# A change to a kernel

A Trainium2 kernel in raw Bass. Each change is traced through the code before it is run; then its result is given, and at the end why.

## The inputs

From the reference program:

~~~python
kernel_name = 'mk_gnn_preln_d2_gnn_r16_14cde9'
~~~

The reference program's inputs, by name, type and shape:

~~~text
x: float32 [3125, 256]
src: int32 [103125]
dst: int32 [103125]
edge_type_16: int32 [103125]
L0_gnn_W1: float32 [256, 256]
L0_gnn_b1: float32 [256]
L0_gnn_W2: float32 [256, 256]
L0_gnn_b2: float32 [256]
L0_gnn_W3: float32 [256, 256]
L0_gnn_b3: float32 [256]
L1_gnn_relvectors: float32 [16, 256]
L1_gnn_w_ih: float32 [768, 256]
L1_gnn_w_hh: float32 [768, 256]
L1_gnn_b_ih: float32 [768]
L1_gnn_b_hh: float32 [768]
~~~

## The kernel

This version passes the check below. Parts that the changes do not touch are left out, as marked.

~~~python
from contextlib import ExitStack
import concourse.bass as bass
from concourse import mybir
ALU = mybir.AluOpType
ACT = mybir.ActivationFunctionType
AX_X = mybir.AxisListType.X
F32, F16, I32 = mybir.dt.float32, mybir.dt.float16, mybir.dt.int32
RADD = bass.bass_isa.ReduceOp.add
RMAX = bass.bass_isa.ReduceOp.max
P = 128
EPS = 1e-5
BANK = 512
SUPER = 2 * P
WINDOW = 12
BATCH = 4
SMALL = 8
REL_ROW = 64
RING = 6
EARLY = 5
FIRST_EARLY = 131
EARLY_RATE = 1.85
AGG_RING = 3
LOADS = 16
class Stream:
    def __init__(self, ctx, nc, name, by=1):
        self.sem, self.by, self.n = ctx.enter_context(nc.semaphore(name)), by, 0
    def mark(self, instruction):
        instruction.then_inc(self.sem, self.by)
        self.n += self.by
        return self.sem, self.n
    @property
    def last(self):
        return self.sem, self.n
def wait(engine, *marks):
    for sem, value in marks:
        engine.wait_ge(sem, value)
def program(nc, x, src, dst, rel, convs, relvec, w_ih_t, w_hh_t, b_ih, b_hh, x1_dram, table_dram, out):
    N, D = x.shape
    E = src.shape[0]
    R = relvec.shape[0]
    T = -(-N // P)
    TAIL = N - (T - 1) * P
    NS = -(-E // SUPER)
    Q = -(-NS // P)
    FULL = E // SUPER
    LEFT = E - FULL * SUPER
    KEYS = T * WINDOW
    CW = N + WINDOW - 1
    HALVES = D // P
    G = 3 * D
    CHUNK = BANK
    NC = -(-N // CHUNK)
    assert BATCH < RING < 2 * BATCH and D == 2 * P and FULL == NS - 1 and 2 * LEFT >= SUPER and TAIL <= REL_ROW - 11 and R <= 16 and NS > 7
    SP, PE, DVE, ACTE, POOL = nc.sync, nc.tensor, nc.vector, nc.scalar, nc.gpsimd
    def rows(t):
        return P if t < T - 1 else TAIL
    with ExitStack() as ctx:
        def sb(name, shape, dt):
            return ctx.enter_context(nc.sbuf_tensor(name, shape, dt))
        def stream(name, by=1):
            return Stream(ctx, nc, name, by)
        count = sb("count", [P, T, CW], F16)
        node_a = sb("node_a", [P, T, 2, D], F16)
        node_b = sb("node_b", [P, T, 2, D], F16)
# ... lines 65 to 87 left out
        def early(n, dt=F32):
            words = flat[:, at[0]:at[0] + 2 * n]
            at[0] += 2 * n
            return words.bitcast(dt)
# ... lines 92 to 102 left out
        ASIDE = CW // 2 - CW // 2 % 2 - 68
        def aside(t, n, first=0):
            return count[:, t, ASIDE + first:ASIDE + first + n]
        assert ASIDE > 128 * (WINDOW - 1) and ASIDE + 4 * NS <= CW
        rank_is = [aside(6 + w // 2, 2 * NS, 2 * NS * (w % 2)) for w in range(WINDOW)]
        low_of = [aside(12 + q, WINDOW * P).rearrange("p (w k) -> p w k", w=WINDOW) for q in range(Q)]
# ... lines 109 to 118 left out
        def piece(of, n, dt=F16):
            size = n if dt == F16 else 2 * n
            words = of[:, at_a[0]:at_a[0] + size]
            at_a[0] += size
            return words if dt == F16 else words.bitcast(dt)
        def while_counting(n, dt=F16):
            return piece(flat_b, n, dt)
# ... lines 126 to 134 left out
        ps = ctx.enter_context(nc.psum_tensor("ps", [P, 8, BANK], F32))
        pe, dve, act, pool = stream("pe_done"), stream("dve_done"), stream("act_done"), stream("pool_done")
        def dma(name, engine, to, of, **kw):
            return stream(name, 16).mark(engine.dma_start(to, of, **kw))
# ... lines 139 to 170 left out
        x_in = [dma(f"x_in{g}", SP, h1[:, g * 6:g * 6 + 6, :],
                    x[g * 6 * P:(g * 6 + 6) * P, :].rearrange("(t p) d -> p t d", p=P)) for g in range((T - 1) // 6)]
        x_tail = dma("x_tail", SP, h1[0:TAIL, T - 1, :], x[(T - 1) * P:N, :])
        weights_in = [dma(f"w{i}_in", SP, weight[i][:, :, :], convs[i][0].rearrange("(f p) d -> p f d", p=P))
                      for i in range(2)]
# ... lines 176 to 210 left out
        def settled(c):
            return -(-(c + 1) * CHUNK * FULL // N) + 3 + c
# ... lines 213 to 241 left out
        for bank, (row, ready) in enumerate(((low_r, low_done), (rank_r, rank_done), (key_r, key_done), (rel_r, rel_done))):
            wait(PE, ready, dve.last if bank == 0 else ready)
            half_bank = ps[:, bank, :].bitcast(F16).rearrange("p (j s) -> p j s", j=2)
            for j in range(2):
# ... lines 246 to 259 left out
        def root_steps(src_ap, dst_ap, tmp):
            done = []
            def root():
                wait(ACTE, dve.last)
                done.append(act.mark(ACTE.activation(tmp[0], src_ap, ACT.Sqrt)))
            def on_dve(instruction):
                def step():
                    wait(DVE, done[-1])
                    done.append(dve.mark(instruction()))
                return step
            return [root,
                    on_dve(lambda: DVE.reciprocal(tmp[1], tmp[0])),
                    on_dve(lambda: DVE.tensor_tensor(tmp[2], tmp[1], tmp[1], ALU.mult)),
                    on_dve(lambda: DVE.tensor_tensor(tmp[2], tmp[2], src_ap, ALU.mult)),
                    on_dve(lambda: DVE.tensor_scalar(tmp[2], tmp[2], -0.5, 1.5, ALU.mult, ALU.add)),
                    on_dve(lambda: DVE.tensor_tensor(dst_ap, tmp[1], tmp[2], ALU.mult))]
        def inverse_root(src_ap, dst_ap, tmp):
            for step in root_steps(src_ap, dst_ap, tmp):
                step()
            wait(DVE, dve.last)
        def norm_x():
            used, ready = [None, None], {}
            def x_tile_of(t):
                return h1[0:rows(t), t, :]
            def total(t):
                m, k = rows(t), t % 2
                wait(ACTE, x_in[t // 6] if t < T - 1 else x_tail)
                if used[k]:
                    wait(ACTE, used[k])
                used[k] = act.mark(ACTE.activation(scaled[k][0:m, :], x_tile_of(t), ACT.Copy,
                                                   accum_out=newt[0:m, 0, t:t + 1]))
            def mean():
                wait(DVE, *used)
                ready["mean"] = dve.mark(DVE.tensor_scalar(negmr[:, :], newt[:, 0, :], -1.0 / D, None, ALU.mult))
            def squares(t):
                m, k = rows(t), t % 2
                wait(ACTE, used[k], ready["mean"])
                used[k] = act.mark(ACTE.activation(scaled[k][0:m, :], x_tile_of(t), ACT.Square, bias=negmr[0:m, t:t + 1],
                                                   accum_out=newt[0:m, 2, t:t + 1]))
            def variance():
                wait(DVE, *used)
                dve.mark(DVE.tensor_scalar(newt[:, 3, :], newt[:, 2, :], 1.0 / D, EPS, ALU.mult, ALU.add))
            def mean_over_deviation():
                wait(DVE, dve.last)
                ready["norm"] = dve.mark(DVE.tensor_tensor(negmr[:, :], negmr[:, :], rstd[:, :], ALU.mult))
            return ([lambda t=t: total(t) for t in range(T)], mean, [lambda t=t: squares(t) for t in range(T)],
                    [variance, *root_steps(newt[:, 3, :], rstd[:, :], [newt[:, i, :] for i in range(3)]),
                     mean_over_deviation])
        def residual_tile(t, b, done, streams, x_read):
            m, k = rows(t), t % 2
            x_loads, x1_stores = streams
            if k in x_read:
                wait(SP, *x_read[k])
            x_here = x_loads[k].mark(SP.dma_start(xt[k][0:m, :], x[t * P:t * P + m, :]))
            wait(DVE, done, dve.last)
            product_read = dve.mark(DVE.scalar_tensor_tensor(
                out=work[k][0:m, :], in0=ps[0:m, b, 0:D], scalar=dinv[0:m, t:t + 1], in1=bias[2][0:m, :],
# ... lines 317 to 331 left out
        def gru_setup(tag, x1_stored, order):
# ... lines 333 to 341 left out
            AHEAD = len(x1_tile)
# ... lines 343 to 346 left out
            def load_x1(i):
                t = order[i]
                return x1_loads[i % AHEAD].mark(SP.dma_start(x1_tile[i % AHEAD][0:rows(t), :],
                                                             x1_dram[t * P:t * P + rows(t), :]))
            x1_here = {i: load_x1(i) for i in range(AHEAD)}
            w_gru_in = [dma(tag + "w_ih_in", SP, w_ih_sb, w_ih_t.rearrange("(f p) g -> p f g", p=P)),
                        dma(tag + "w_hh_in", SP, w_hh_sb, w_hh_t.rearrange("(f p) g -> p f g", p=P))]
            def spread(v):
                return v.rearrange("(p d) -> p d", p=1).to_broadcast([P, v.shape[0]])
            b_gru_in = [dma(tag + "b_rz_in", SP, bias_rz, spread(b_ih[0:2 * D])), dma(tag + "b_rz2_in", SP, bias_rz2, spread(b_hh[0:2 * D])),
                        dma(tag + "b_in_in", SP, bias_in, spread(b_ih[2 * D:G])), dma(tag + "b_hn_in", SP, bias_hn, spread(b_hh[2 * D:G]))]
            norms_here = dve.last
            H_BANK, RZ_BANK, N_BANK = 3, (4, 5), (6, 7)
            h_here, h_turned, n_done, n_sum, z_read, result, kept = {}, {}, {}, {}, {}, {}, {}
            bias_here = []
            def make_h(i):
                t, k = order[i], i % AHEAD
                m = rows(t)
                wait(ACTE, x1_here[i], norms_here)
                if i >= AHEAD:
                    wait(ACTE, kept[i - AHEAD])
                h_here[i] = act.mark(ACTE.activation(h_tile[k][0:m, :], x1_tile[k][0:m, :], ACT.Relu,
                                                     bias=negmr[0:m, t:t + 1], scale=rstd[0:m, t:t + 1]))
# ... lines 370 to 382 left out
            def gru_tile(i, sums, halves):
# ... lines 384 to 397 left out
                for n, (l, w, f) in enumerate([(sums[f], w_ih_sb, f) for f in range(HALVES)] +
                                              [(hs[f], w_hh_sb, f) for f in range(HALVES)]):
                    done = PE.matmul(ps[0:m, rz, 0:2 * D], l, w[:, f, 0:2 * D], start=(n == 0), stop=(n == 2 * HALVES - 1))
                rz_done = pe.mark(done)
                for col, ls, w in ((0, sums, w_ih_sb), (D, hs, w_hh_sb)):
                    for f in range(HALVES):
                        done = PE.matmul(ps[0:m, nn, col:col + D], ls[f], w[:, f, 2 * D:G], start=(f == 0),
                                         stop=(f == HALVES - 1))
                n_done[i] = pe.mark(done)
                if i + 1 < T:
                    turn_h(i + 1)
# ... lines 409 to 440 left out
        with nc.If(verdict_reg == 0):
            def window(s):
                return ps[:, s % RING, 0:KEYS].rearrange("p (t w) -> p t w", w=WINDOW)
            why = "the verdict above: every start is a destination, 0 to N - 1"
            first = {}
            def load_starts(engine, kind, s):
                if s % LOADS == 0:
                    n = min(LOADS, NS - s)
                    first[kind] = nc.values_load_multi_w_load_instructions(
                        starts[:, s:s + n], engines=[kind], min_val=0, max_val=N - 1,
                        skip_runtime_bounds_check_because=why)[1]
                return first[kind][s % LOADS]
# ... lines 453 to 458 left out
            def one_hot(to, keys, s0, n, width):
                iota = iota2[:, 0:2 * width].rearrange("p (k j) -> p k j", j=2).unsqueeze(1).to_broadcast([P, n, width, 2])
                key = keys.rearrange("p (s j) -> p s j", j=2)[:, s0:s0 + n, :].unsqueeze(2).to_broadcast([P, n, width, 2])
                return dve.mark(DVE.tensor_tensor(to[:, 0:n, :, :], iota, key, ALU.is_equal))
            def add_first(s):
                start = load_starts(DVE, mybir.EngineType.DVE, s)
                wait(DVE, product[s], written[s])
                if s:
                    wait(DVE, added[s - 1])
                column = count[:, :, bass.ds(start, 1)]
                added[s] = dve.mark(DVE.tensor_tensor(column, column, window(s)[:, :, 0:1], ALU.add))
            def write_rest(s):
                start = load_starts(ACTE, mybir.EngineType.Activation, s)
                wait(ACTE, product[s])
                if s:
                    wait(ACTE, written[s - 1])
                to = count[:, :, 1:CW][:, :, bass.ds(start, WINDOW - 1)]
                written[s] = act.mark(ACTE.activation(to, window(s)[:, :, 1:WINDOW], ACT.Copy))
            SCALE1 = float(2 ** 11)
            step_diag = CW + P
            def loops(op, first=0, end=T):
                full = min(end, T - 1)
                start = first * step_diag
                diagonal = flat[:, start:start + (full - first) * step_diag].rearrange("p (t c) -> p t c", c=step_diag)[:, :, 0:P]
                done = dve.mark(DVE.tensor_tensor(diagonal, diagonal,
                                                  ident16[:, :].unsqueeze(1).to_broadcast([P, full - first, P]), op))
                if end == T:
                    tail = count[0:TAIL, T - 1, (T - 1) * P:N]
                    done = dve.mark(DVE.tensor_tensor(tail, tail, ident16[0:TAIL, 0:TAIL], op))
                return done
            beside = {}
            def at_superblock(s, step):
                beside.setdefault(s, []).append(step)
            def lanes(q):
                return min(P, NS - q * P)
            CNT, HIST = ps[:, 6, 0:WINDOW * Q], ps[:, 7, 0:T]
            seen = {}
            def rank_is_step(w):
                seen[w] = dve.mark(DVE.tensor_scalar(rank_is[w], rank_k, float(w), None, ALU.is_equal))
            def count_step(w):
                wait(PE, seen[w], seen["clear"])
                for q in range(Q):
                    for j in range(2):
                        last = PE.matmul(ps[0:lanes(q), 6, w * Q + q:w * Q + q + 1],
                                         rank_is[w].rearrange("p (s j) -> p s j", j=2)[:, q * P:q * P + lanes(q), j],
                                         ones16[:, :], start=(j == 0), stop=(j == 1))
                seen["counts"] = pe.mark(last)
            def nodes_step():
                wait(DVE, made_w)
                wait(DVE, dve.mark(DVE.tensor_tensor(node_i, steps_w, first_node.unsqueeze(1).to_broadcast([P, WINDOW, Q]), ALU.add)))
                dve.mark(DVE.tensor_scalar(low_i, node_i, P - 1, None, ALU.bitwise_and))
                wait(DVE, dve.mark(DVE.tensor_scalar(high_i, node_i, 7, None, ALU.arith_shift_right)))
                dve.mark(DVE.tensor_copy(low_h, low_i))
                seen["nodes"] = dve.mark(DVE.tensor_copy(high_h, high_i))
            def tile_numbers(n):
                return iota2.rearrange("p (k j) -> p k j", j=2)[:, 0:n, 0]
            def low_of_step(q):
                wait(DVE, seen["nodes"])
                dve.mark(DVE.tensor_tensor(low_of[q], tile_numbers(P).unsqueeze(1).to_broadcast([P, WINDOW, P]),
                                           low_h[:, :, q].unsqueeze(2).to_broadcast([P, WINDOW, P]), ALU.is_equal))
            high_flat = high_of.rearrange("p w q k -> p (w q) k")
            def high_of_step():
                wait(DVE, seen["nodes"])
                seen["high"] = dve.mark(DVE.tensor_tensor(
                    high_flat, tile_numbers(T).unsqueeze(1).to_broadcast([P, WINDOW * Q, T]),
                    high_h.rearrange("p w q -> p (w q)").unsqueeze(2).to_broadcast([P, WINDOW * Q, T]), ALU.is_equal))
            def times_counts_step():
                wait(DVE, seen["counts"], seen["high"])
                seen["weighted"] = dve.mark(DVE.tensor_tensor(high_flat, high_flat,
                                                              CNT.unsqueeze(2).to_broadcast([P, WINDOW * Q, T]), ALU.mult))
            def histogram_step():
                wait(PE, seen["weighted"])
                for w in range(WINDOW):
                    for q in range(Q):
                        last = PE.matmul(HIST, low_of[q][0:lanes(q), w, :], high_of[0:lanes(q), w, q, :],
                                         start=(w == 0 and q == 0), stop=(w == WINDOW - 1 and q == Q - 1))
                seen["degrees"] = pe.mark(last)
            def degree_step():
                wait(DVE, seen["degrees"])
                dve.mark(DVE.tensor_scalar(degree[:, 3, :], HIST, 1.0, None, ALU.add))
            spare = [agg[:, f, h * D:(h + 1) * D] for f in range(HALVES) for h in range(2)] + [n[:, :] for n in scaled]
            table, shaped, turned_high = {}, {}, {}
            def table_factors():
                wait(DVE, dve.last)
                wait(DVE, dve.mark(DVE.tensor_scalar(dscale[:, :], dinv[:, :], SCALE1, None, ALU.mult)))
                dve.mark(DVE.tensor_tensor(newt[:, 0, :], rstd[:, :], dscale[:, :], ALU.mult))
                seen["factors"] = dve.mark(DVE.tensor_tensor(newt[:, 1, :], negmr[:, :], dscale[:, :], ALU.mult))
            def shape_step(t):
                m = rows(t)
                wait(ACTE, seen["factors"])
                if t >= len(spare):
                    wait(ACTE, table[t - len(spare)])
                elif t >= 4:
                    wait(ACTE, seen["squares"])
                shaped[t] = act.mark(ACTE.activation(spare[t % len(spare)][0:m, :], h1[0:m, t, :], ACT.Relu,
                                                     bias=newt[0:m, 1, t:t + 1], scale=newt[0:m, 0, t:t + 1]))
            def high_step(t):
                m = rows(t)
                wait(ACTE, shaped[t])
                turned_high[t] = act.mark(ACTE.activation(node_a[0:m, t, 0, :], spare[t % len(spare)][0:m, :], ACT.Copy))
            def low_step(t):
                m = rows(t)
                wait(DVE, turned_high[t])
                table[t] = dve.mark(DVE.tensor_tensor(node_a[0:m, t, 1, :], spare[t % len(spare)][0:m, :],
                                                      node_a[0:m, t, 0, :], ALU.subtract))
            behind = 2 * BATCH
# ... lines 565 to 569 left out
            def clear_step():
                seen["clear"] = dve.mark(DVE.memset(CNT, 0.0))
            at_superblock(0, clear_step)
            for w in range(WINDOW):
                at_superblock(w, lambda w=w: rank_is_step(w))
                at_superblock(w + 2, lambda w=w: count_step(w))
            at_superblock(WINDOW, nodes_step)
            for q in range(Q):
                at_superblock(WINDOW + 1 + q, lambda q=q: low_of_step(q))
            at_superblock(WINDOW + 1 + Q, high_of_step)
            at_superblock(WINDOW + 2 + Q + behind, times_counts_step)
# ... lines 581 to 583 left out
            for i, step in enumerate(root_steps(degree[:, 3, :], dinv[:, :], [degree[:, i, :] for i in range(3)])):
                at_superblock(s + (behind + i if i else 0), step)
            for t in range(T):
                at_superblock(t, totals[t])
# ... lines 588 to 591 left out
            s += T + behind
            at_superblock(s, lambda: seen.update(squares=act.last))
            at_superblock(s, factors[0])
            at_superblock(s, factors[1])
# ... lines 596 to 598 left out
            for t in range(T):
                at_superblock(s + 2 * t, lambda t=t: shape_step(t))
                at_superblock(s + 2 * t + 1, lambda t=t: high_step(t))
                at_superblock(s + 2 * t + behind + 3, lambda t=t: low_step(t))
            early_out = [stream(f"early_out{f}", 16) for f in range(HALVES)]
            flat_dram = table_dram.rearrange("n d -> (n d)")
            def early_dram(c):
                size = P * HALVES * CHUNK
                return flat_dram[c * size:(c + 1) * size].rearrange("(p f k) -> p f k", f=HALVES, k=CHUNK)
            looped, early_free = {}, {}
            def early_loops(c):
                wait(DVE, written[settled(c) - 1], added[settled(c) - 1])
                looped[c] = loops(ALU.add, c * CHUNK // P, (c + 1) * CHUNK // P)
            for c in range(EARLY):
                at_superblock(settled(c) + behind, lambda c=c: early_loops(c))
                assert settled(c) + behind < FIRST_EARLY + c * 4 * T / EARLY_RATE
            assert FIRST_EARLY + EARLY * 4 * T / EARLY_RATE < NS
            def early_products():
                for c in range(EARLY):
                    wait(PE, looped[c], written[settled(c) - 1], added[settled(c) - 1])
                    for f in range(HALVES):
                        if c:
                            wait(PE, early_free[f])
                        for t in range(T):
                            k = rows(t)
                            if c == 0 and f == 0:
                                wait(PE, table[t], *([seen["degrees"], degrees_read[0]] if t == 0 else []))
                            for part in range(2):
                                last = PE.matmul(ps[:, 6 + f, :], node_a[0:k, t, part, f * P:(f + 1) * P],
                                                 count[0:k, t, c * CHUNK:(c + 1) * CHUNK],
                                                 start=(t == 0 and part == 0), stop=(t == T - 1 and part == 1))
                                if t == T - 1 and part == 1:
                                    summed = pe.mark(last)
                                    wait(ACTE, summed, *([early_out[f].last] if c else [table[T - 1]]))
                                    early_free[f] = act.mark(ACTE.activation(agg[:, f, :], ps[:, 6 + f, :], ACT.Copy,
                                                                             scale=1.0 / SCALE1))
# ... lines 635 to 639 left out
            degrees_read = []
            at_superblock(FIRST_EARLY - 1, lambda: degrees_read.append(dve.last))
            batches = -(-NS // BATCH)
            for b in range(batches + 2):
# ... lines 644 to 647 left out
                made_here = []
                if b < batches:
                    k, half = b % 2, BATCH // 2
                    if s0 % SMALL == 0:
                        g, m = s0 // SMALL, min(SMALL, NS - s0)
                        made_here.append(lambda: one_hot(rel_hot[g % 2], rel_k, s0, m, R))
                        if b == 0:
                            one_hot(rank_hot[0], rank_k, 0, SMALL, WINDOW)
                    elif s0 + BATCH < NS:
                        g, m = (s0 + BATCH) // SMALL, min(SMALL, NS - s0 - BATCH)
                        made_here.append(lambda: one_hot(rank_hot[g % 2], rank_k, s0 + BATCH, m, WINDOW))
                    made_here.append(lambda: one_hot(low_hot[k], low_k, s0, n, P))
                    for i0 in range(0, n, half):
                        made_here.append(lambda i0=i0: hot.update(dict.fromkeys(
                            range(s0 + i0, s0 + i0 + half),
                            one_hot(key_hot[k][:, i0:, :, :], key_k, s0 + i0, min(half, n - i0), KEYS))))
                    if b >= 2:
                        wait(DVE, batch_used[b - 2])
                while adds or made_here:
                    if made_here and len(made_here) >= len(adds):
                        made_here.pop(0)()
                    if adds:
                        add_first(adds.pop(0))
                    elif made_here:
                        made_here.pop(0)()
                if b < batches:
                    for s in range(s0, s0 + n):
                        i, g = s - s0, s // SMALL
                        wait(PE, hot[s])
                        if s >= RING:
                            wait(PE, written[s - RING], added[s - RING])
                        for j in range(2):
                            PE.matmul(ps[:, s % RING, 0:KEYS], low_hot[b % 2][:, i, :, j], key_hot[b % 2][:, i, :, j],
                                      start=(j == 0), stop=False, skip_group_check=True)
                            last = PE.matmul(ps[REL_ROW:REL_ROW + R, s % RING, (T - 1) * WINDOW:KEYS],
                                             rel_hot[g % 2][:, s % SMALL, :, j], rank_hot[g % 2][:, s % SMALL, :, j],
                                             start=False, stop=(j == 1), skip_group_check=True)
                        product[s] = pe.mark(last)
                        batch_used[b] = pe.last
                        write_rest(s)
                        for step in beside.pop(s, []):
                            step()
                        while issued < (s - FIRST_EARLY + 1) * EARLY_RATE:
                            next(products, None)
                            issued += 1
            assert not beside and next(products, "over") == "over"
            wait(PE, written[NS - 1], added[NS - 1])
            wait(DVE, written[NS - 1], added[NS - 1])
            with_loops = loops(ALU.add, EARLY * CHUNK // P)
            wait(SP, pe.last, written[NS - 1], added[NS - 1], *[o.last for o in early_out])
            early_here = {c: dma(f"early_in{c}", SP,
                                 flat_b[:, c * 2 * HALVES * CHUNK:(c + 1) * 2 * HALVES * CHUNK].bitcast(F32)
                                 .rearrange("p (f k) -> p f k", f=HALVES), early_dram(c)) for c in range(EARLY)}
            wait(PE, with_loops)
            state = {"agg": 0, "w": 0}
            agg_free, w_free = {}, {}
            def scale_step():
                absw = [agg[:, i, :].rearrange("p (f d) -> p f d", f=HALVES) for i in range(2)]
                wait(ACTE, *weights_in, *biases_in, rel_in, *[o.last for o in early_out])
                for i in range(2):
                    act.mark(ACTE.activation(absw[i], weight[i][:, :, :], ACT.Abs))
                    act.mark(ACTE.activation(scaled[i][:, :], bias[i][:, :], ACT.Abs))
                wait(PE, act.mark(ACTE.activation(work[1][REL_ROW:REL_ROW + R, :], work[0][REL_ROW:REL_ROW + R, :], ACT.Abs)))
                for i in range(2):
                    for f in range(HALVES):
                        summed = pe.mark(PE.matmul(ps[:, 6 + i, 0:D], column_ones, absw[i][:, f, :], start=(f == 0),
                                                   stop=(f == HALVES - 1)))
                wait(DVE, summed)
                for i in range(2):
                    w_free[6 + i] = dve.mark(DVE.tensor_reduce(fours[:, i:i + 1], ps[:, 6 + i, 0:D], AX_X, ALU.max))
                    dve.mark(DVE.tensor_reduce(fours[:, 2 + i:3 + i], scaled[i][:, :], AX_X, ALU.max))
                relmaxed = dve.mark(DVE.tensor_reduce(bounds[REL_ROW:REL_ROW + R, 7:8], work[1][REL_ROW:REL_ROW + R, :], AX_X, ALU.max))
                wait(POOL, relmaxed)
                reduced = pool.mark(POOL.partition_all_reduce(fours[:, 4:5], bounds[:, 7:8], P, RMAX))
                wait(DVE, dve.last, reduced)
                TOP = 16.0
                wait(DVE, dve.mark(DVE.scalar_tensor_tensor(out=bounds[:, 0:1], in0=fours[:, 0:1], scalar=TOP, in1=fours[:, 2:3],
                                                            op0=ALU.mult, op1=ALU.add)))
                wait(DVE, dve.mark(DVE.scalar_tensor_tensor(out=bounds[:, 1:2], in0=fours[:, 1:2], scalar=bounds[:, 0:1],
                                                            in1=fours[:, 3:4], op0=ALU.mult, op1=ALU.add)))
                dve.mark(DVE.tensor_scalar(bounds[:, 2:3], fours[:, 4:5], TOP, None, ALU.max))
                wait(DVE, dve.last)
                dve.mark(DVE.tensor_scalar(bounds[:, 0:2], bounds[:, 0:2], 1.0, None, ALU.max))
                wait(DVE, dve.last)
                one = 1 << 23
                wait(DVE, dve.mark(DVE.tensor_scalar(bounds[:, 4:7].bitcast(I32), bounds[:, 0:3].bitcast(I32), 0x7F800000, None,
                                                     ALU.bitwise_and)))
                dve.mark(DVE.tensor_scalar(scales[:, 0:3].bitcast(I32), bounds[:, 4:7].bitcast(I32), -1.0, float((2 * 127 + 14) * one),
                                           ALU.mult, ALU.add))
                scales_in = dve.mark(DVE.tensor_scalar(scales[:, 3:6].bitcast(I32), bounds[:, 4:7].bitcast(I32), float(-14 * one), None,
                                                       ALU.add))
                seen["scales"] = scales_in
                return scales_in
            chunks = [0, NC - 1, *range(1, NC - 1)]
            order = [t for c in chunks for t in range(c * CHUNK // P, min((c + 1) * CHUNK // P, T))]
            def sum_edges(nodes, table, c, f, tail_rows, between):
                cols = min(CHUNK, N - c * CHUNK)
                b = state["agg"] % AGG_RING
                state["agg"] += 1
                if b in agg_free:
                    wait(PE, agg_free[b])
                ready_first = [t for t in order if t != T - 1] if c == chunks[0] and f == 0 else range(T - 1)
                for n, t in enumerate([*ready_first, T - 1]):
                    k = P if t < T - 1 else tail_rows
                    if c == chunks[0] and f == 0:
                        wait(PE, table[t])
                    for part in range(2):
                        last = PE.matmul(ps[:, b, 0:cols], nodes[0:k, t, part, f * P:(f + 1) * P],
                                         count[0:k, t, c * CHUNK:c * CHUNK + cols],
                                         start=(n == 0 and part == 0), stop=(n == T - 1 and part == 1))
                    if n == T // 2:
                        between()
                return b, cols, pe.mark(last)
            def evacuate(summed, to, inverse_scale, agg_read):
                b, cols, done = summed
                wait(ACTE, done, *agg_read)
                agg_free[b] = act.mark(ACTE.activation(to[:, 0:cols], ps[:, b, 0:cols], ACT.Copy, scale=inverse_scale))
                return agg_free[b]
            def first_layer(nodes, table, inverse_scale, early_steps, steps, start_steps):
                waiting, left = list(early_steps), []
                def some():
                    if waiting:
                        waiting.pop(0)()
                for i, c in enumerate(range(EARLY, NC)):
                    halves = []
                    for f in range(HALVES):
                        summed = sum_edges(nodes, table, c, f, TAIL, lambda: None if i == 0 and f == 0 else some())
                        if f == 0:
                            if i == 0:
                                start_steps()
                            while left:
                                left.pop(0)()
                        halves.append(evacuate(summed, agg[:, f, :], inverse_scale, [pe.last]))
                        some()
                    left = steps(c, agg, halves)
                while waiting or left:
                    (waiting or left).pop(0)()
            def layer(nodes, table, tail_rows, inverse_scale, steps, sums_in, sums_free=(), at_end=None):
                waiting = []
                read = {k: list(sums_free) for k in range(len(sums_in))}
                spread = len(sums_in) > 1
                def next_step():
                    if waiting:
                        waiting.pop(0)()
                for i, c in enumerate(chunks):
                    halves = []
                    k = i % len(sums_in)
                    for f in range(HALVES):
                        summed = sum_edges(nodes, table, c, f, tail_rows, next_step if spread else lambda: None)
                        if not spread and f == 0 and waiting:
                            while waiting:
                                next_step()
                            read[k] = [pe.last]
                        halves.append(evacuate(summed, sums_in[k][f], inverse_scale, read[k]))
                        if spread:
                            next_step()
                    assert not waiting
                    if spread and i:
                        read[1 - k] = [pe.last]
                    waiting = steps(c, sums_in[k], halves)
                if at_end:
                    at_end()
                while waiting:
                    next_step()
            def by_tile(tile, flush):
                def steps(c, sums, halves):
                    return [*[lambda t=t: tile(t, t * P - c * CHUNK, halves) for t in order if t * P // CHUNK == c], flush]
                return steps
            one_buffer = [[agg[:, f, :] for f in range(HALVES)]]
            def conv_tile(i, t, at_col, halves, w_in, sums=agg):
                m = rows(t)
                b = 4 + state["w"] % 4
                state["w"] += 1
                if b in w_free:
                    wait(PE, w_free[b])
                wait(PE, *halves, w_in)
                for f in range(HALVES):
                    done = PE.matmul(ps[0:m, b, 0:D], sums[:, f, at_col:at_col + m], weight[i % 2][:, f, :], start=(f == 0),
                                     stop=(f == HALVES - 1))
                return b, pe.mark(done)
            work_free = {0: None, 1: None}
            def relu_tiles(i, nodes_next, new):
                def start():
                    wait(DVE, act.last, dve.last)
                    wait(DVE, dve.mark(DVE.tensor_scalar(dscale[:, :], dinv[:, :], scales[:, i:i + 1], None, ALU.mult)))
                def tile(t, at_col, halves):
                    finish(t, *conv_tile(i, t, at_col, halves, weights_in[i]))
                lows, shaped = [], {}
                def finish(t, b, done):
                    m, k = rows(t), t % 2
                    wait(DVE, done, *shaped.get(k, []))
                    w_free[b] = dve.mark(DVE.scalar_tensor_tensor(
                        out=work[k][0:m, :], in0=ps[0:m, b, 0:D], scalar=dinv[0:m, t:t + 1], in1=bias[i][0:m, :],
                        op0=ALU.mult, op1=ALU.add))
                    flush()
                    wait(DVE, w_free[b], *([work_free[k]] if work_free[k] else []))
                    ready = dve.mark(DVE.tensor_scalar(scaled[k][0:m, :], work[k][0:m, :], 0.0, dscale[0:m, t:t + 1],
                                                       ALU.max, ALU.mult))
                    shaped[k] = [ready]
                    wait(ACTE, ready)
                    lows.append((t, act.mark(ACTE.activation(nodes_next[0:m, t, 0, :], scaled[k][0:m, :], ACT.Copy))))
                def flush():
                    while lows:
                        t, high = lows.pop()
                        m, k = rows(t), t % 2
                        wait(DVE, high)
                        new[t] = dve.mark(DVE.tensor_tensor(nodes_next[0:m, t, 1, :], scaled[k][0:m, :],
                                                            nodes_next[0:m, t, 0, :], ALU.subtract))
                        work_free[k] = new[t]
                return start, tile, finish, flush
            table2 = {}
            start, tile, finish, flush = relu_tiles(0, node_b, table2)
            def start_steps():
                wait(ACTE, scale_step())
                start()
            def early_chunk(c):
                first = c * CHUNK // P
                sums = (flat_b[:, c * 2 * HALVES * CHUNK:(c + 1) * 2 * HALVES * CHUNK].bitcast(F32)
                        .rearrange("p (f k) -> p f k", f=HALVES))
                def step():
                    tiles = range(first, first + CHUNK // P)
                    done = [conv_tile(0, t, (t - first) * P, [early_here[c]], weights_in[0], sums) for t in tiles]
                    wait(ACTE, pe.last)
                    wait(DVE, pe.last)
                    for t, (b, product_here) in zip(tiles, done):
                        finish(t, b, product_here)
                    flush()
                return step
            first_layer(node_a, table, 1.0 / SCALE1, [early_chunk(c) for c in range(EARLY)], by_tile(tile, flush),
                        start_steps)
            wait(SP, pe.last)
            weights_in.append(dma("w2_in", SP, weight[0][:, :, :], convs[2][0].rearrange("(f p) d -> p f d", p=P)))
            table3 = {}
            start, tile, _, flush = relu_tiles(1, node_a, table3)
            start()
            layer(node_b, table2, TAIL, scales[:, 3:4], by_tile(tile, flush), one_buffer)
            wait(DVE, pe.last, rel_in, seen["scales"])
            wait(ACTE, dve.mark(DVE.memset(node_b[:, T - 1, :, :], 0.0)))
            relation = slice(REL_ROW, REL_ROW + R)
            rel_again = dma("rel_again", SP, xt[0][relation, :], relvec)
            wait(ACTE, rel_again)
            high = act.mark(ACTE.activation(node_b[relation, T - 1, 0, :], xt[0][relation, :], ACT.Copy, scale=scales[relation, 2:3]))
            wait(DVE, high)
            rel_table = dve.mark(DVE.scalar_tensor_tensor(
                out=node_b[relation, T - 1, 1, :], in0=xt[0][relation, :], scalar=scales[relation, 2:3],
                in1=node_b[relation, T - 1, 0, :], op0=ALU.mult, op1=ALU.subtract))
            wait(SP, rel_table)
            x_tile = [xt[0][:, :], xt[1][:, :], weight[1][:, 0, :], weight[1][:, 1, :]]
            x_loads = [stream(f"x_again{k}", 16) for k in range(len(x_tile))]
            x1_stores = [stream(f"x1_out{k}", 16) for k in range(len(x_tile))]
            x_here, x1_read = {}, {}
            table4 = {}
            order_of = {t: i for i, t in enumerate(order)}
            def load_x(i):
                t, k = order[i], i % len(x_tile)
                wait(SP, *x1_read.get(i - len(x_tile), []))
                x_here[t] = x_loads[k].mark(SP.dma_start(x_tile[k][0:rows(t), :], x[t * P:t * P + rows(t), :]))
            def norm_steps(c, sums, halves):
                tiles = [t for t in order if t * P // CHUNK == c]
                first, end = tiles[0], tiles[-1] + 1
                cols = slice(first, end)
                x1 = {t: x_tile[order_of[t] % len(x_tile)][0:rows(t), :] for t in tiles}
                def step():
                    stored = {}
                    done, x1_here, stats_here = {}, {}, {}
                    for t in tiles:
                        done[t] = conv_tile(2, t, t * P - c * CHUNK, halves, weights_in[2])
                    wait(DVE, dve.last, act.last)
                    for t in tiles:
                        m, k = rows(t), t % 2
                        b, product_here = done[t]
                        wait(DVE, product_here)
                        w_free[b] = dve.mark(DVE.scalar_tensor_tensor(
# ... lines 921 to 929 left out
                        wait(DVE, dve.mark(DVE.bn_aggr(moments[0:m, t, :], stats[0:m, k, :])))
                    wait(DVE, dve.mark(DVE.tensor_scalar(newt[:, 3, cols], moments[:, cols, 1], EPS, None, ALU.add)))
                    inverse_root(newt[:, 3, cols], rstd[:, cols], [newt[:, i, cols] for i in range(3)])
                    wait(DVE, dve.last)
                    wait(DVE, dve.mark(DVE.scalar_tensor_tensor(out=negmr[:, cols], in0=moments[:, cols, 0], scalar=-1.0,
                                                                in1=rstd[:, cols], op0=ALU.mult, op1=ALU.mult)))
                    for n, of in enumerate((rstd, negmr)):
                        ready = dve.mark(DVE.tensor_scalar(newt[:, n, cols], of[:, cols], scales[:, 2:3], None, ALU.mult))
                    wait(ACTE, ready)
                    for t in tiles:
# ... lines 940 to 957 left out
            def take_loops_out():
                wait(DVE, pe.last)
                loops_out.append(loops(ALU.subtract))
            loops_out = []
            layer(node_a, table3, TAIL, scales[:, 4:5], norm_steps, one_buffer, at_end=take_loops_out)
            wait(PE, *loops_out)
            gru = gru_setup("", [s.last for s in x1_stores], order)
            def gru_step(t, at_col, sums, halves):
                gru(order_of[t], [sums[f][:, at_col:at_col + rows(t)] for f in range(HALVES)], halves)
            def gru_steps(c, sums, halves):
                return [lambda t=t: gru_step(t, t * P - c * CHUNK, sums, halves) for t in order if t * P // CHUNK == c]
            two_buffers = one_buffer + [[weight[f][:, :, :].rearrange("p f d -> p (f d)") for f in range(HALVES)]]
            layer(node_b, table4, REL_ROW + R, scales[:, 5:6], gru_steps, two_buffers, [pe.last, dve.last])
        for s, n in zip(streams, counted):
            s.n = n
        with nc.Else():
            def settle(*engines, also=()):
                for engine in engines:
                    wait(engine, pe.last, dve.last, act.last, *also)
# ... lines 977 to 1002 left out
            def handoff(name):
                return ctx.enter_context(nc.semaphore(name))
            def take(engine, sem, n):
                engine.wait_ge(sem, n)
                engine.sem_inc(sem, -n)
# ... lines 1008 to 1010 left out
            EDGE_BLOCKS, EDGES_LEFT = E // P, E % P
            def banks():
                return [(c, c * BANK, min(BANK, N - c * BANK)) for c in range(-(-N // BANK))]
            def each_edge_block(products, table=None, relations=False):
                message_here, relation_row_here = gathered.get("now", (None, None))
                def block(k, ids, i):
                    SP.dma_start(target_id[0:k, :], ids(dst)).then_inc(target_here, 16)
                    take(DVE, target_here, 16)
                    DVE.tensor_scalar(hot[0:k, :], node_iota[0:k, :], target_id[0:k, :], None, ALU.is_equal).then_inc(hot_here, 1)
                    if table is not None:
                        SP.dma_start(source_id[0:k, :], ids(src)).then_inc(source_here, 16)
                        take(POOL, source_here, 16)
                        POOL.indirect_dma_start(out=message[0:k, :], out_offset=None, in_=table,
                                                in_offset=bass.IndirectOffsetOnAxis(ap=source_id[0:k, 0:1], axis=0)
                                                ).then_inc(message_here.sem, 16)
# ... lines 1026 to 1036 left out
                with nc.Fori(0, EDGE_BLOCKS) as i:
                    block(P, lambda v: v[0:EDGE_BLOCKS * P].rearrange("(b p) -> b p", p=P)[bass.ds(i, 1), :]
                          .rearrange("b p -> p b"), i)
                if EDGES_LEFT:
                    block(EDGES_LEFT, lambda v: v[EDGE_BLOCKS * P:E].rearrange("(p b) -> p b", b=1), EDGE_BLOCKS)
                blocks = EDGE_BLOCKS + (EDGES_LEFT > 0)
                if table is not None:
                    message_here.n += 16 * blocks
                if relations:
                    relation_row_here.n += 16 * blocks
            def clear(bank, cols):
                return pe.mark(PE.matmul(ps[:, bank, 0:cols], zeros_g[:, 0:P], zeros_g[:, 0:cols], start=True, stop=False,
                                         skip_group_check=True))
            clear(0, T)
            def count_block(k):
                for t in range(T):
                    m = rows(t)
                    last = PE.matmul(ps[0:m, 0, t:t + 1], hot[0:k, t * P:t * P + m], ones_g[0:k, 0:1], start=False,
                                     stop=False, skip_group_check=True)
                return last
# ... lines 1057 to 1066 left out
            table_out = stream("table_out", 16)
            def sum_all(nodes, loops, relations):
                gathered["now"] = stream(f"message_here{table_out.n}", 16), stream(f"relation_row_here{table_out.n}", 16)
                settle(SP, also=[table_out.last])
                table_out.mark(SP.dma_start(table_dram[0:(T - 1) * P, :].rearrange("(t p) d -> p t d", p=P),
                                            nodes[:, 0:T - 1, :]))
                table_out.mark(SP.dma_start(table_dram[(T - 1) * P:N, :], nodes[0:TAIL, T - 1, :]))
                wait(POOL, table_out.last)
                for f in range(HALVES):
                    settle(PE, also=[table_out.last])
                    for c, _, cols in banks():
                        clear(c, cols)
                    settle(DVE)
                    def sum_block(k):
                        for rows_of in (message, relation_row)[:2 if relations else 1]:
                            for c, start, cols in banks():
                                last = PE.matmul(ps[:, c, 0:cols], rows_of[0:k, f * P:(f + 1) * P], hot[0:k, start:start + cols],
                                                 start=False, stop=False, skip_group_check=True)
                        return last
                    each_edge_block(sum_block, table_dram, relations)
                    if loops:
                        for t in range(T):
                            m, c = rows(t), t * P // BANK
                            PE.matmul(ps[:, c, t * P - c * BANK:t * P - c * BANK + m], nodes[0:m, t, f * P:(f + 1) * P],
                                      ident[0:m, 0:m], start=False, stop=False, skip_group_check=True)
                    for c, _, cols in banks():
                        pe.mark(PE.matmul(ps[:, c, 0:cols], zeros_g[:, 0:P], zeros_g[:, 0:cols], start=False, stop=True,
                                          skip_group_check=True))
                    settle(DVE)
                    for c, start, cols in banks():
                        dve.mark(DVE.tensor_copy(sums[:, f, start:start + cols], ps[:, c, 0:cols]))
            def product_tile(t, w):
                settle(PE)
                for f in range(HALVES):
                    last = PE.matmul(ps[0:rows(t), 7, 0:D], sums[:, f, t * P:t * P + rows(t)], w[:, f, :], start=(f == 0),
                                     stop=(f == HALVES - 1))
                return pe.mark(last)
            for i, (nodes, following) in enumerate(((a32, b32), (b32, a32))):
                sum_all(nodes, True, False)
                for t in range(T):
                    m, k = rows(t), t % 2
# ... lines 1108 to 1120 left out
            for t in range(T):
                m, k = rows(t), t % 2
                done = product_tile(t, weight[0])
                settle(SP)
                residual_tile(t, 7, done, streams_g, x_read_g)
                settle(ACTE)
                act.mark(ACTE.activation(b32[0:m, t, :], xt[k][0:m, :], ACT.Relu, bias=negmr[0:m, t:t + 1],
# ... lines 1128 to 1134 left out
_INPUTS = ("x", "src", "dst", "edge_type_16", "L0_gnn_W1", "L0_gnn_b1", "L0_gnn_W2", "L0_gnn_b2", "L0_gnn_W3",
           "L0_gnn_b3", "L1_gnn_relvectors", "L1_gnn_w_ih", "L1_gnn_w_hh", "L1_gnn_b_ih", "L1_gnn_b_hh")
def kernel(**inputs):
# ... lines 1138 to 1143 left out
    for name in _INPUTS:
# ... lines 1145 to 1149 left out
        ap[name] = nc.dram_tensor(f"in_{name}", a.shape, mb.dt.from_np(a.dtype), kind="ExternalInput").ap()
    shape = tuple(arrays["in_x"].shape)
    out = nc.dram_tensor("out_0", shape, mb.dt.float32, kind="ExternalOutput").ap()
    x1 = nc.dram_tensor("x1_scratch", shape, mb.dt.float32, kind="Internal").ap()
    table = nc.dram_tensor("table_scratch", shape, mb.dt.float32, kind="Internal").ap()
    convs = [(ap[f"L0_gnn_W{i}"], ap[f"L0_gnn_b{i}"]) for i in (1, 2, 3)]
    program(nc, ap["x"], ap["src"], ap["dst"], ap["edge_type_16"], convs, ap["L1_gnn_relvectors"], ap["L1_gnn_w_ih"],
            ap["L1_gnn_w_hh"], ap["L1_gnn_b_ih"], ap["L1_gnn_b_hh"], x1, table, out)
    result = run_bass_kernel_spmd(nc, [arrays], core_ids=[0])
    return result.results[0]["out_0"]
~~~

## The check

Each version is built for the chip and then run in the instruction-level simulator with its race detector on. The run must end, and the outputs must be finite and agree with the reference within bounds. A version can fail by a data race, a semaphore race, a deadlock, NaN or inf, wrong values, a read of memory that it has not written, or a refusal by the build. The simulator fills memory that was never written with NaN and refuses most reads of bytes that still belong to an earlier tile.

## Change 1, to the kernel above

~~~diff
--- before.py
+++ after.py
@@ -755,9 +755,10 @@
                         last = PE.matmul(ps[:, b, 0:cols], nodes[0:k, t, part, f * P:(f + 1) * P],
                                          count[0:k, t, c * CHUNK:c * CHUNK + cols],
                                          start=(n == 0 and part == 0), stop=(n == T - 1 and part == 1))
-                    if n == T // 2:
-                        between()
-                return b, cols, pe.mark(last)
+                    if n == T - 1:
+                        done = pe.mark(last)
+                    between(n)
+                return b, cols, done
             def evacuate(summed, to, inverse_scale, agg_read):
                 b, cols, done = summed
                 wait(ACTE, done, *agg_read)
@@ -765,20 +766,19 @@
                 return agg_free[b]
             def first_layer(nodes, table, inverse_scale, early_steps, steps, start_steps):
                 waiting, left = list(early_steps), []
-                def some():
-                    if waiting:
+                def between(i, f, n):
+                    if i == 0 and f == 0 and n == T // 2:
+                        start_steps()
+                    elif n in (T // 4, T // 2, 3 * T // 4, T - 1) and (i or f or n > T // 2) and waiting:
                         waiting.pop(0)()
                 for i, c in enumerate(range(EARLY, NC)):
                     halves = []
                     for f in range(HALVES):
-                        summed = sum_edges(nodes, table, c, f, TAIL, lambda: None if i == 0 and f == 0 else some())
+                        summed = sum_edges(nodes, table, c, f, TAIL, lambda n: between(i, f, n))
                         if f == 0:
-                            if i == 0:
-                                start_steps()
                             while left:
                                 left.pop(0)()
                         halves.append(evacuate(summed, agg[:, f, :], inverse_scale, [pe.last]))
-                        some()
                     left = steps(c, agg, halves)
                 while waiting or left:
                     (waiting or left).pop(0)()
@@ -793,7 +793,7 @@
                     halves = []
                     k = i % len(sums_in)
                     for f in range(HALVES):
-                        summed = sum_edges(nodes, table, c, f, tail_rows, next_step if spread else lambda: None)
+                        summed = sum_edges(nodes, table, c, f, tail_rows, (lambda n: next_step() if n == T // 2 else None) if spread else lambda n: None)
                         if not spread and f == 0 and waiting:
                             while waiting:
                                 next_step()
~~~

### Trace

1. Hunk by hunk.
- `sum_edges`: `done = pe.mark(last)` moves inside the loop under `if n == T - 1:`; `between(n)` is called on every trip, after the mark. It touches `pe_done` and banks 0 to 2.
- `first_layer`: `some()` is gone. `between(i, f, n)` runs `start_steps()` at the middle of the first pass and pops early chunks at up to four points per pass. It touches banks 4 to 7, `agg`, `scaled`, `work`, `node_b`, `dscale`, `scales`.
- `first_layer` calls: `start_steps()` after the first pass and `some()` after each evacuation are removed.
- `layer`: the callback takes `n` and acts only at `n == T // 2`.

2. Are the callback points distinct and in the right order? `KEYS = T * WINDOW` fits a 512-column bank, so T is at most 42. Chunks beyond `EARLY = 5` exist with four tiles each, so T exceeds 20. With T = 40 as a trial value the points are 10, 20, 30 and 39. Pass i=0, f=0: n=10 fails `(i or f or n > T // 2)`; n=20 runs `start_steps()`; n=30 pops chunk 0; n=39 pops chunk 1. Pass f=1: 10, 20, 30 pop chunks 2, 3, 4; 39 finds `waiting` empty. Each early chunk is issued once, after `start_steps`. The lambdas capture `i` and `f` but are called at once, so late binding does no harm.

3. Does the semaphore value returned for a pass still cover its matmuls? At n=39 the final matmul is marked first, so `done` belongs to it, and only then does `between(39)` add conv marks. If the order were the reverse, `last` would be marked after other marks, but it is not. `done` is a local of `sum_edges`; `conv_tile` and `step` have their own. Closed by `if n == T - 1: done = pe.mark(last)` standing above `between(n)`.

4. Can `start_steps` inside an open accumulation corrupt it? The first pass uses `b = state["agg"] % AGG_RING` = 0. `scale_step` issues `PE.matmul(ps[:, 6 + i, 0:D], ..., start=(f == 0)...`, banks 6 and 7. The Trainium skill's PSUM page states that a first matmul clears written bits only over its own 2 KiB bank and written quadrants, so bank 0's partial sum survives. Conv tiles use `4 + state["w"] % 4`, 4 to 7. Later passes use 1, 2, 0. No overlap.

5. Are banks 6 and 7 free at that earlier moment? Their last users are the early products, read by ACTE into `agg`. `scale_step` puts ACTE behind `*[o.last for o in early_out]`, and PE waits on the later ACTE mark of `work[1]`. Those ACTE marks follow the early evacuations in its queue, and the cumulative `act_done` value covers them. First conv tiles then take 4, 5, 6, 7; `w_free[6 + i]` from the `tensor_reduce` guards 6 and 7. Banks 4 and 5 were window banks; `wait(PE, written[NS - 1], added[NS - 1])` came before.

6. `agg` is the buffer most at risk: `absw` lives in it. ACTE writes it with Abs, PE reads it, and the first evacuation writes `agg[:, 0, :]`. ACTE waits for `early_out` before the Abs writes, so the DMA reads are over. The evacuation receives `[pe.last]`, evaluated after `sum_edges` returns, thus above both `scale_step` marks and the two early chunks. `wait(ACTE, done, *agg_read)` closes the write after read. For f=1, `agg[:, 1, :]` gets an equally late `pe.last`.

7. `scaled` was part of `spare`, read by DVE in `low_step`. Does moving Abs earlier uncover those reads? ACTE waited `table[T - 1]` before its first early evacuation, which is the last low step, and the value is cumulative. That wait precedes `scale_step` in ACTE's queue. Closed there. `work[0]` holds relation rows loaded under `rel_in`; ACTE waits that, and `start()` puts DVE behind `act.last` before `finish` writes `work`.

8. DVE's bound computations used to follow the whole first pass through `summed`; now they overlap its second half. Do they write anything PE reads there? They write `fours`, `bounds`, `scales`, `dscale`. The allocations are left out, but the f=1 pass reads the same `node_a` and `count` columns' kind of data, and layers two and three reread `count`, all after these writes; an overlap would already damage sums in the passing order. The new interval reads `nodes[0:k, t, part, 0:P]` and `count[0:k, t, 2560:3072]`; f=1 reads other `node_a` columns, so strictly that argument covers only `count`. For `node_a`, the remaining chunks with f=0 reread precisely those columns after the writes, which supplies the missing part.

9. Early chunk, first trip, c=0. `conv_tile` waits `early_here[0]` and `weights_in[0]`, reads `flat_b[:, 0:2048]`. `finish` writes `node_b` tiles 0 to 3, each 512 halves: the same 2048. `wait(ACTE, pe.last)` and `wait(DVE, pe.last)` stand between, after all four marks. Middle chunk c=2: 4096 to 6144, tiles 8 to 11. Last c=4: 8192 to 10240, tiles 16 to 19. Other chunks' data are untouched. `dscale` was completed under the wait inside `start()`.

10. Consecutive early chunks share `work` and `scaled`. `finish` waits `shaped[k]` before rewriting `work[k]`, and `work_free[k]` before rewriting `scaled[k]`. Each step ends in `flush()`, so `lows` is empty when the next step or the pending `left` tiles begin. Initially `work_free` is None; the DVE reads of `scaled` in `scale_step` are covered by `dve.last` in `start()`.

11. What went with the removed `some()` and `start_steps()`? No wait but their own. At i=1, f=0, `left` still runs before `evacuate`, whose `pe.last` covers its reads of `agg`. After i=0 nothing remains in `waiting`.

12. Can a cycle arise? PE stops at T // 2 for ACTE's Abs; ACTE needs loads and `early_out`, all earlier. DVE needs `summed`, POOL needs `relmaxed`. ACTE then waits `scales_in`. None waits on the unfinished bank 0 group, since its evacuation is emitted after. Every wait names a mark already emitted, so the issue order itself is a valid completion order.

13. In `layer`, the expression parses as a lambda returning the conditional; `next_step` fires once at `T // 2`, the old place. The unspread case takes `n` and returns None. `at_end` is unaffected. The bodies of the GRU tile are partly left out; their call point does not move.

14. Weighing: no open fault remains. The riskiest new access is `scale_step` and two early chunks running inside the bank 0 pass, followed by the rewrite of `agg[:, 0, :]`; `evacuate(..., [pe.last])` closes it. The forecast is a pass, with residual doubt in unprinted allocations.

Verdict before the run: it passes the check (chance of passing: 88 in 100).

### Result

The version passed the check.

## Why change 1 passed

A near version failed with a data race:

~~~text
RaceCondition: Single-core race (core 0)
WRITE(node_b) without proper synchronization with prior op READ(node_b) which is PE instruction #2358, but this WRITE is only synchronized with PE instructions through #2357.
Prior Instruction I-13432 :  PE Matmult wait:S[w0_in]>=16 out=[dt.float32@ps_set+3584:[[4096, 128], [1, 256]]] in=[dt.float32@weight0_set:[[512, 128], [1, 256]], dt.float32@node_b_set+1408:[[6400, 128], [1, 128]]] start_tensor_calc=True stop_tensor_calc=False tile_size=(128, 128) tile_position=(0, 0) 
[cut]
~~~

From that version to this one:

~~~diff
--- before.py
+++ after.py
@@ -756,6 +756,8 @@
                                          count[0:k, t, c * CHUNK:c * CHUNK + cols],
                                          start=(n == 0 and part == 0), stop=(n == T - 1 and part == 1))
+                    if n == T - 1:
+                        done = pe.mark(last)
                     between(n)
-                return b, cols, pe.mark(last)
+                return b, cols, done
             def evacuate(summed, to, inverse_scale, agg_read):
                 b, cols, done = summed
~~~

The place that could break is the callback at `n == T - 1`. There `between(n)` emits an early chunk whose `conv_tile` calls take `pe_done` values by `pe.mark`. In the near version `return b, cols, pe.mark(last)` counted the pass's final matmul after those four marks, although that matmul stands before them on PE. PE's increments come in program order, since the Trainium skill's TensorE page has matmuls complete in that order. With a count of v before the callback, `pe.last` after the chunk was v+4. The real increments to v+4 are the pass's final matmul and only three conv tiles.

The message fits. `ps_set+3584` is bank 7, the fourth tile. `node_b_set+1408` is chunk 1, f=0, column 384. The row of 6400 fp32 words gives T = 25, so chunk 1 is popped at n = 24. Its read is #2358, and synchronization reaches only #2357, likely the third tile's marked matmul. Words 1408 to 1535 are tile 5's low half, so the writer is likely the DVE subtract in `flush`.

Here `done = pe.mark(last)` precedes `between(n)`, so counted order equals issue order and `wait(DVE, pe.last)` covers all four tiles. The rule comes from the code's `Stream.mark` and that page.

The trace in hindsight. The forecast was right. Step 3 decided it: it names the reverse order as the danger and closes it with the line that differs from the near version. Step 2 has a false phrase: "Chunks beyond EARLY = 5 exist with four tiles each". With T = 25 from the near message there are seven chunks, and chunk 6 holds tile 24 alone. The trial value T = 40 was labelled as such; the real points are 6, 12, 18 and 24, with the same pops: chunks 0 and 1 in the first pass, 2, 3 and 4 in the second. Step 8 and the closing doubt rested on left-out allocations; the pass settles them for the simulator only. A chip was not run.

To carry over. When a callback that marks a counting semaphore is moved between an instruction and that instruction's own mark, check that counts are still assigned in the order in which the engine completes the instructions.
